# A change to a kernel

A Trainium2 kernel in Tile for eight cores. Each change is traced through the code before it is run; then its result is given, and at the end why.

## The reference

~~~python
import numpy as np
import jax
import jax.numpy as jnp
def _softmax(x, axis=-1):
    return jax.nn.softmax(x, axis=axis)
def _gelu(x):
    return jax.nn.gelu(x, approximate=True)
def _silu(x):
    return jax.nn.silu(x)
def _sigmoid(x):
    return jax.nn.sigmoid(x)
def _layernorm(x, axis=-1, eps=1e-05):
    m = jnp.mean(x, axis=axis, keepdims=True)
    v = jnp.var(x, axis=axis, keepdims=True)
    return (x - m) / jnp.sqrt(v + eps)
def _scatter_add(tgt, idx, src, axis=0):
    return tgt.at[idx].add(src)
def _segment_sum(src, seg, n):
    return jax.ops.segment_sum(src, seg, n)
kernel_name = 'mk_macaron_d1_jaxref_r8_fd63cd'
def setup_float32(seed: int=0):
    np.random.seed(seed)
    _w = jnp.asarray
    def _L0_attn_setup():
        import jax, jax.numpy as jnp
        import numpy as np
        B, N, D = (2, 256, 128)
        H, FD, HD = (16, 16, 64)
        ENC = 64
        EPS = 1e-12
        RD = 4.0
        RRD = 2.0
        R2 = float(np.sqrt(2.0))
        def taylor_exp(x):
            x2 = (x[..., :, None] * x[..., None, :]).reshape(*x.shape[:-1], FD * FD) / R2
            return jnp.concatenate([jnp.ones_like(x[..., :1]), x / RRD, x2 / RD], axis=-1)
        key = jax.random.key(0)
        ks = jax.random.split(key, 7)
        s = 1.0 / np.sqrt(D)
        x = jax.random.normal(ks[0], (B, N, D), dtype=jnp.float32)
        Wq = jax.random.normal(ks[1], (H * FD, D), dtype=jnp.float32) * s
        Wk = jax.random.normal(ks[2], (H * FD, D), dtype=jnp.float32) * s
        Wv = jax.random.normal(ks[3], (H * HD, D), dtype=jnp.float32) * s
        Wk_enc = jax.random.normal(ks[4], (H * FD, D), dtype=jnp.float32) * s
        Wv_enc = jax.random.normal(ks[5], (H * HD, D), dtype=jnp.float32) * s
        Wout = jax.random.normal(ks[6], (D, H * HD), dtype=jnp.float32) * s
        return {'x': x, 'Wq': Wq, 'Wk': Wk, 'Wv': Wv, 'Wk_enc': Wk_enc, 'Wv_enc': Wv_enc, 'Wout': Wout}
    _L0_attn_in = _L0_attn_setup()
    def _L0_ffn_setup():
        import jax, jax.numpy as jnp
        import numpy as np
        from math import ceil
        CAPACITY_FACTOR = 2.0
        MIN_CAPACITY = 4
        key = jax.random.key(0)
        ks = jax.random.split(key, 4)
        B, S, D, Di, E = (4, 256, 128, 512, 8)
        x = jax.random.normal(ks[0], (B, S, D), dtype=jnp.float32)
        Wr = jax.random.normal(ks[1], (D, E), dtype=jnp.float32) * D ** (-0.5)
        W1 = jax.random.normal(ks[2], (E, D, Di), dtype=jnp.float32) * D ** (-0.5)
        b1 = jnp.zeros((E, Di), dtype=jnp.float32)
        W2 = jax.random.normal(ks[3], (E, Di, D), dtype=jnp.float32) * Di ** (-0.5)
        b2 = jnp.zeros((E, D), dtype=jnp.float32)
        return {'x': x, 'Wr': Wr, 'W1': W1, 'b1': b1, 'W2': W2, 'b2': b2}
    _L0_ffn_in = _L0_ffn_setup()
    _d = {'L0_attn_x': _L0_attn_in['x'], 'L0_attn_Wq': _L0_attn_in['Wq'], 'L0_attn_Wk': _L0_attn_in['Wk'], 'L0_attn_Wv': _L0_attn_in['Wv'], 'L0_attn_Wk_enc': _L0_attn_in['Wk_enc'], 'L0_attn_Wv_enc': _L0_attn_in['Wv_enc'], 'L0_attn_Wout': _L0_attn_in['Wout'], 'L0_ffn_Wr': _L0_ffn_in['Wr'], 'L0_ffn_W1': _L0_ffn_in['W1'], 'L0_ffn_b1': _L0_ffn_in['b1'], 'L0_ffn_W2': _L0_ffn_in['W2'], 'L0_ffn_b2': _L0_ffn_in['b2']}
    _x0 = _d['L0_attn_x']
    _d['L0_attn_x'] = jax.random.normal(jax.random.fold_in(jax.random.key(0), 1), (16, 256, 128), dtype=_x0.dtype)
    del _x0
    return _d
def reference_float32(L0_attn_x, L0_attn_Wq, L0_attn_Wk, L0_attn_Wv, L0_attn_Wk_enc, L0_attn_Wv_enc, L0_attn_Wout, L0_ffn_Wr, L0_ffn_W1, L0_ffn_b1, L0_ffn_W2, L0_ffn_b2):
    def _L0_attn_ref(x, Wq, Wk, Wv, Wk_enc, Wv_enc, Wout):
        import jax, jax.numpy as jnp
        import numpy as np
        B, N, D = (2, 256, 128)
        H, FD, HD = (16, 16, 64)
        ENC = 64
        EPS = 1e-12
        RD = 4.0
        RRD = 2.0
        R2 = float(np.sqrt(2.0))
        def taylor_exp(x):
            x2 = (x[..., :, None] * x[..., None, :]).reshape(*x.shape[:-1], FD * FD) / R2
            return jnp.concatenate([jnp.ones_like(x[..., :1]), x / RRD, x2 / RD], axis=-1)
        b, n, _ = x.shape
        q = (x @ Wq.T).reshape(b, n, H, FD).transpose(0, 2, 1, 3)
        k = (x @ Wk.T).reshape(b, n, H, FD).transpose(0, 2, 1, 3)
        v = (x @ Wv.T).reshape(b, n, H, HD).transpose(0, 2, 1, 3)
        x_enc = x[:, :ENC]
        k_enc = (x_enc @ Wk_enc.T).reshape(b, ENC, H, FD).transpose(0, 2, 1, 3)
        v_enc = (x_enc @ Wv_enc.T).reshape(b, ENC, H, HD).transpose(0, 2, 1, 3)
        k_enc_f = taylor_exp(k_enc)
        q_f = taylor_exp(q)
        k_f = taylor_exp(k)
        A_qk = jnp.einsum('bhnd,bhmd->bhnm', q_f, k_f)
        A_qk = jnp.tril(A_qk)
        y1 = jnp.einsum('bhnm,bhme->bhne', A_qk, v)
        A_qk2 = jnp.einsum('bhnd,bhmd->bhnm', q_f, k_enc_f)
        y2 = jnp.einsum('bhnm,bhme->bhne', A_qk2, v_enc)
        k_state = k_enc_f.sum(axis=2, keepdims=True) + jnp.cumsum(k_f, axis=2)
        z = 1.0 / ((q_f * k_state).sum(axis=-1) + EPS)
        out = (y1 + y2) * z[..., None]
        out = out.transpose(0, 2, 1, 3).reshape(b, n, H * HD)
        return out @ Wout.T
    def _L0_ffn_ref(x, Wr, W1, b1, W2, b2):
        import jax, jax.numpy as jnp
        import numpy as np
        from math import ceil
        CAPACITY_FACTOR = 2.0
        MIN_CAPACITY = 4
        B, S, D = x.shape
        E = Wr.shape[1]
        N = B * S
        k = max(MIN_CAPACITY, ceil(N * CAPACITY_FACTOR / E))
        xt = x.reshape(N, D)
        scores = jax.nn.softmax(xt @ Wr, axis=-1)
        G, idx = jax.lax.top_k(scores.T, k)
        X_in = xt[idx]
        h = jax.nn.gelu(jnp.einsum('ekd,edh->ekh', X_in, W1) + b1[:, None, :], approximate=False)
        X_e = jnp.einsum('ekh,ehd->ekd', h, W2) + b2[:, None, :]
        contrib = (G[..., None] * X_e).reshape(E * k, D)
        out = jnp.zeros((N, D), dtype=x.dtype).at[idx.reshape(-1)].add(contrib)
        return out.reshape(B, S, D)
    x = L0_attn_x
    x = x + 0.5 * _L0_ffn_ref(_layernorm(x, axis=-1), L0_ffn_Wr, L0_ffn_W1, L0_ffn_b1, L0_ffn_W2, L0_ffn_b2)
    x = x + _L0_attn_ref(_layernorm(x, axis=-1), L0_attn_Wq, L0_attn_Wk, L0_attn_Wv, L0_attn_Wk_enc, L0_attn_Wv_enc, L0_attn_Wout)
    x = x + 0.5 * _L0_ffn_ref(_layernorm(x, axis=-1), L0_ffn_Wr, L0_ffn_W1, L0_ffn_b1, L0_ffn_W2, L0_ffn_b2)
    return x
_drawn_inputs = setup_float32
def setup_float32(seed=0):
    import zlib
    import numpy as np
    out = dict(_drawn_inputs(seed))
    spreads = {'L0_ffn_b1': (0.0, 0.1), 'L0_ffn_b2': (0.0, 0.1)}
    factors = {}
    for name, (base, spread) in spreads.items():
        noise = np.random.default_rng([zlib.crc32(name.encode()), seed]).standard_normal(out[name].shape)
        drawn = base * np.exp(spread * noise) if base else spread * noise
        out[name] = jnp.asarray(drawn.astype(out[name].dtype))
    for name, factor in factors.items():
        out[name] = (out[name] * factor).astype(out[name].dtype)
    return out
def setup_inputs():
    return {k: jnp.asarray(v).astype(jnp.bfloat16) for k, v in setup_float32(0).items()}
def reference(**inputs):
    out = reference_float32(**{k: v.astype(jnp.float32) for k, v in inputs.items()})
    return jax.tree.map(lambda v: v.astype(jnp.bfloat16), out)
~~~

## The kernel

This version passes the check below.

~~~python
from contextlib import nullcontext
import numpy as np
import ml_dtypes
import concourse.bass as bass
from concourse import mybir
from concourse.libnrt import ArmIdentity, PhysicalAddress, get_dma_mask_from_physical
F32 = mybir.dt.float32
BF16 = mybir.dt.bfloat16
F16 = mybir.dt.float16
ACTF = mybir.ActivationFunctionType
ALU = mybir.AluOpType
AX = mybir.AxisListType
GROUPS = [list(range(8))]
NT = 16
ROUNDS = 5
HP = 400
PH = 1
ACTX = (3,5,7,9,10)
CAP = 1024
VT0 = (0,0,1,0)
def input_shard_spec():
    c8 = ("core_a", "core_b", "hbm")
    return {"L0_attn_x": (c8, None, None), "L0_attn_Wq": (c8, None), "L0_attn_Wk": (c8, None), "L0_attn_Wk_enc": (c8, None),
            "L0_attn_Wv": (c8, None), "L0_attn_Wv_enc": (c8, None), "L0_attn_Wout": (None, c8)}
def _consts():
    bf = ml_dtypes.bfloat16
    p = np.arange(128)
    t = p % NT
    dif = np.eye(128)
    dif[127, :] -= 1.0
    cb = np.concatenate([np.eye(128), dif], 1).astype(np.float32).astype(bf)
    offs = [(t + 1) / 17.0 ** (r + 1) for r in range(ROUNDS)] + [0.0 * t]
    selt = (t[:, None] == np.arange(NT + 1)[None, :])
    upd = np.zeros((128, ROUNDS, NT + 1))
    for r in range(ROUNDS):
        upd[:, r, :NT] = -(17.0 ** -(r + 1))
        upd[:, r, NT] = NT * 17.0 ** -(r + 1) + offs[r + 1] - (offs[r] if r else 0.0)
    msk = np.stack([(p // 16) % 2 == 0, (p // 16) % 2 == 1], 1)
    cf = np.concatenate([np.eye(128), offs[0][:, None], msk, selt, upd.reshape(128, -1)], 1).astype(np.float32)
    return cb, cf
class Pump:
    def __init__(self):
        self.q = []
    def add(self, gen):
        self.q.append([gen, 0])
    def slot(self):
        for it in list(self.q):
            if it[1] > 0:
                it[1] -= 1
                continue
            try:
                n = next(it[0])
                it[1] = (n or 1) - 1
            except StopIteration:
                self.q.remove(it)
    def drain(self):
        while self.q:
            for it in self.q:
                it[1] = 0
            self.slot()
def kernel(tc, ins, outs):
    nc = tc.nc
    x_in = ins["L0_attn_x"]
    out = outs[0]
    V, S, G, T = nc.vector, nc.scalar, nc.gpsimd, nc.tensor
    with tc.sbuf_pool(name="cst", bufs=1) as cp, tc.sbuf_pool(name="wk", bufs=2) as wp, \
            tc.psum_pool(name="ps", bufs=2) as pp:
        def px_t(dt=F32, name="px"):
            return pp.tile([128, 512], dt, name=name, tag="px", bufs=2)
        def one(dt=F32, name="one"):
            return pp.tile([128, 512 if dt == F32 else 1024], dt, name=name, tag="one", bufs=2)
        def big(name="big"):
            return pp.tile([128, 512], F32, name=name, tag="big", bufs=3)
        def aux(dt=F32, name="aux"):
            return pp.tile([128, 512 if dt == F32 else 1024], dt, name=name, tag="aux", bufs=1)
        cb_, cf_ = _consts()
        xb = cp.tile([128, 4, 128], BF16, name="xb")
        nc.sync.dma_start(out=xb[:], in_=x_in[:, :, :].rearrange("b (c p) d -> p (b c) d", p=128))
        cb = cp.tile([128, 256], BF16, name="cb")
        S.dma_start(out=cb[:], in_=nc.inline_tensor(cb_, name="c_b")[:, :])
        wr = cp.tile([128, 8], BF16, name="wr")
        S.dma_start(out=wr[:], in_=ins["L0_ffn_Wr"][:, :])
        S.preload_act_table_set("gelu_and_others")
        cf = cp.tile(list(cf_.shape), F32, name="cf")
        nc.sync.dma_start(out=cf[:], in_=nc.inline_tensor(cf_, name="c_f")[:, :])
        w1 = cp.tile([128, 8, 512], BF16, name="w1")
        w1p = cp.tile([128, 8, 512], BF16, name="w1p")
        w2 = cp.tile([128, 8, 4, 128], BF16, name="w2")
        w1r = cp.tile([128, 6, 512], BF16, name="w1r")
        w1rs = ins["L0_ffn_W1"][:, 127:128, :].rearrange("e d h -> d e h").to_broadcast([128, 8, 512])
        w1s = ins["L0_ffn_W1"][:, :, :].rearrange("e d h -> d e h")
        w2s = ins["L0_ffn_W2"][:, :, :].rearrange("e (p c) d -> p e c d", c=4)
        nc.sync.dma_start(out=w1[:, 0:2], in_=w1s[:, 0:2])
        nc.sync.dma_start(out=w1p[127:128, :, :], in_=ins["L0_ffn_b1"][:, :])
        nc.sync.dma_start(out=w1[:, 2:4], in_=w1s[:, 2:4])
        wnat = cp.tile([128, 4, 128], BF16, name="wnat")
        for j, k in enumerate(("Wv", "Wv_enc", "Wout")):
            nc.sync.dma_start(out=wnat[:, j, :], in_=ins["L0_attn_" + k][:, :])
        for j, k in enumerate(("Wq", "Wk", "Wk_enc")):
            nc.sync.dma_start(out=wnat[32 * j:32 * j + 32, 3, :], in_=ins["L0_attn_" + k][:, :])
        nc.sync.dma_start(out=w2[:, 0:2], in_=w2s[:, 0:2])
        nc.sync.dma_start(out=w1r[:, 0:2], in_=w1rs[:, 2:4])
        nc.sync.dma_start(out=w1[:, 4:8], in_=w1s[:, 4:8])
        nc.sync.dma_start(out=w2[:, 2:4], in_=w2s[:, 2:4])
        nc.sync.dma_start(out=w1r[:, 2:6], in_=w1rs[:, 4:8])
        nc.sync.dma_start(out=w2[:, 4:8], in_=w2s[:, 4:8])
        identb, dif = cb[:, 0:128], cb[:, 128:256]
        identf = cf[:, 0:128]
        thr0 = cf[:, 128:129]
        mska = cf[:, 129:131]
        NU = ROUNDS * (NT + 1)
        warm = cp.tile([128, 512], BF16, name="warm")
        V.memset(warm[:], 1.0)
        nhalf = cp.tile([128, 4], F32, name="nhalf")
        V.memset(nhalf[:], -0.5)
        nones = cp.tile([128, 128], F32, name="nones")
        V.memset(nones[:], -1.0 / 128)
        hib = {}
        for f in (1, 2):
            for b in range(2):
                h = cp.tile([128, 2, 128], BF16, name="hi%d%d" % (f, b))
                G.memset(h[:, :, 127:128], 1.0)
                hib[f, b] = h
        gbp = [cp.tile([128, 128], BF16, name="gbp%d" % f) for f in range(2)]
        for f in range(2):
            G.memset(gbp[f][:], 0.0)
        def prep_w1(e, eng):
            p = px_t(name="pw")
            T.matmul(p[:], lhsT=dif, rhs=w1[:, e, :], start=True, stop=True)
            if eng is S:
                S.copy(w1p[0:127, e, :], p[0:127, :])
            else:
                V.tensor_copy(w1p[0:127, e, :], p[0:127, :])
        def sub_w1(e, ne):
            V.tensor_tensor(w1p[0:127, e:e + ne, :], w1[0:127, e:e + ne, :], w1r[0:127, e - 2:e - 2 + ne, :], ALU.subtract)
        def eng_last(eng):
            return [i for i in nc.cur_bb.bb.instructions if i.engine == eng][-1]
        def dve_last():
            return [i for i in nc.cur_bb.bb.instructions if i.engine == mybir.EngineType.DVE][-1]
        last = {}
        def stats(x, nm, b):
            st = wp.tile([128, 2, 6], F32, name=nm + "st", tag="st", bufs=2)
            mv = wp.tile([128, 2, 2], F32, name=nm + "mv", tag="mv", bufs=4)
            for k in range(2):
                V.bn_stats(st[:, k, :], x[:, 2 * b + k, :])
            for k in range(2):
                V.bn_aggr(mv[:, k, :], st[:, k, :])
            ve = wp.tile([128, 2], F32, name=nm + "ve", tag="ve", bufs=2)
            V.tensor_scalar(ve[:], mv[:, :, 1], 1e-5, None, ALU.add)
            rs = wp.tile([128, 2], F32, name=nm + "rs", tag="rs", bufs=4)
            last["pow"] = G.tensor_tensor(rs[:], ve[:], nhalf[:, 0:2], ALU.pow).ins
            return mv, rs
        def hi_of(x, nm, b, mv, rs, eng=None):
            hi = hib[1 if nm == "f1" else 2, b]
            for k in range(2):
                (eng or V).tensor_scalar(hi[:, k, 0:127], x[:, 2 * b + k, 0:127], mv[:, k, 0:1], rs[:, k:k + 1], ALU.subtract, ALU.mult)
            return hi
        def hi_T(hi, hiT, b):
            pt = one(BF16, name="pt")
            for k in range(2):
                T.transpose(pt[:, k * 128:(k + 1) * 128], hi[:, k, :], identb)
            V.tensor_copy(hiT[:, b * 256:(b + 1) * 256], pt[:, 0:256])
        def xhat1(x, nm, b, mv, rs, hiT):
            hi_T(hi_of(x, nm, b, mv, rs), hiT, b)
        wrc = cp.tile([128, 8], F32, name="wrc")
        def scores(nm, pl, b0, nb, rss, sc, scr):
            raw = pl.rearrange("p (b e) -> p b e", e=8)
            mx = wp.tile([128, nb], F32, name=nm + "mx", tag="mx", bufs=2)
            V.tensor_reduce(mx[:], raw, AX.X, ALU.max)
            lg = wp.tile([128, nb, 8], F32, name=nm + "lg", tag="lg", bufs=2)
            V.tensor_tensor(lg[:], raw, mx[:, :, None].to_broadcast([128, nb, 8]), ALU.subtract)
            for j, rs in enumerate(rss):
                V.tensor_tensor(lg[:, 2 * j:2 * j + 2], lg[:, 2 * j:2 * j + 2], rs[:, :, None].to_broadcast([128, 2, 8]), ALU.mult)
            th = wp.tile([128, nb, 8], F32, name=nm + "th", tag="th", bufs=2)
            S.activation(th[:], lg[:], ACTF.Tanh, scale=-0.5)
            V.tensor_scalar(th[:], th[:], 1.0, None, ALU.add)
            V.reciprocal(th[:], th[:])
            V.tensor_scalar(th[:], th[:], 2.0, -1.0, ALU.mult, ALU.add)
            sm = wp.tile([128, nb], F32, name=nm + "sm", tag="sm", bufs=2)
            V.tensor_reduce(sm[:], th[:], AX.X, ALU.add)
            V.reciprocal(sm[:], sm[:])
            for j in range(nb // 2):
                V.tensor_tensor(scr[:, b0 + 2 * j:b0 + 2 * j + 2], th[:, 2 * j:2 * j + 2, :, None].to_broadcast([128, 2, 8, NT]),
                                sm[:, 2 * j:2 * j + 2, None, None].to_broadcast([128, 2, 8, NT]), ALU.mult)
            V.tensor_tensor(sc[:, b0:b0 + nb, :], th[:],
                            sm[:, :, None].to_broadcast([128, nb, 8]), ALU.mult)
        def keyrep(nm, scr, kb, b):
            kT = one(name="kT")
            for k in range(2):
                T.transpose(kT[:, k * 128:(k + 1) * 128], scr[:, 2 * b + k].rearrange("p e t -> p (e t)"), identf)
            (S.copy if nm == "f2" and b == 0 else V.tensor_copy)(kb[:, b * 256:(b + 1) * 256], kT[:, 0:256])
        def pool_last():
            return [i for i in nc.cur_bb.bb.instructions if i.engine == mybir.EngineType.Pool][-1]
        def search(nm, sc, kb, gates, wait1, wait2):
            fi = 0 if nm == "f1" else 1
            if nm == "f1":
                yield 2
                with tc.issue_after([i for i in nc.cur_bb.bb.instructions if i.engine == mybir.EngineType.PE][-1]):
                    keyrep("f1", scr, kb1, 0)
                    keyrep("f1", scr, kb1, 1)
            vals = cp.tile([128, 512], F32, name=nm + "vals")
            with tc.collective(replica_groups=GROUPS, shared_outs=[vals[:]], sems=1) as cc:
                inc = cc.remote_dma_broadcast_einops(vals[:], kb[:], remote_sem=cc.sems[0],
                                                     rearrange="R (S t) n -> S (R t) n")
                cc.wait_inc(cc.sems[0], inc, acquire=[vals[:]])
            if nm == "f1":
                late_dmas()
                gather_weights()
            yield wait1
            upd = upds[fi]
            thr = thr0
            def count(thr):
                junk = wp.tile([128, 512], BF16, name=nm + "junk", tag="junk")
                cnt = wp.tile([128, 1], F16, name=nm + "cnt", tag="cnt")
                cnt_ins[0] = V.tensor_scalar(junk[:], vals[:], thr, None, ALU.is_ge, ALU.add, accum_out=cnt[:])
                return cnt
            cnt_ins = [None]
            n0 = len(nc.cur_bb.bb.instructions)
            with tc.issue_after(last["evac"]):
                cnt = count(thr)
            last["hold"] = [i for i in nc.cur_bb.bb.instructions[n0:] if i.engine == mybir.EngineType.DVE][0]
            if True:
                for r in range(ROUNDS):
                    pc = aux(name="pc")
                    yield 2 if r or nm == "f1" else 1
                    with tc.issue_after(eng_last(mybir.EngineType.PE)):
                        T.matmul(pc[:, 0:NT + 1], lhsT=cnt[:, 0:1].to_broadcast([128, 128]), rhs=selt[:], start=True, stop=True)
                    if nm == "f2" and r < PH:
                        last["pehold"] = eng_last(mybir.EngineType.PE)
                    if r:
                        V.tensor_tensor(upd[:, r, NT:NT + 1], thr, upd[:, r, NT:NT + 1], ALU.add)
                    jk = wp.tile([128, NT + 1], F32, name=nm + "jk", tag="jk")
                    thrt = wp.tile([128, 1], F32, name=nm + "thr", tag="thr", bufs=3)
                    V.scalar_tensor_tensor(jk[:], pc[:, 0:NT + 1], CAP - 0.5, upd[:, r, :], ALU.is_lt, ALU.mult, accum_out=thrt[:])
                    thr = thrt[:, 0:1]
                    if r + 1 < ROUNDS:
                        cnt = count(thr)
            lov = thrt
            trecv = wp.tile([128, 8, 1], F32, name=nm + "trecv", tag="trecv")
            with tc.collective(replica_groups=GROUPS, shared_outs=[trecv[:]], sems=1) as cc:
                inc = cc.remote_dma_broadcast_einops(trecv[:], lov[:], remote_sem=cc.sems[0],
                                                     repeat="R p f -> S p R f")
                cc.wait_inc(cc.sems[0], inc, acquire=[trecv[:]])
            yield wait2
            yield from hp(gating(nm, fi, trecv, sc, gates))
        def gating(nm, fi, trecv, sc, gates):
            g = wp.tile([128, 4, 8], F32, name=nm + "g", tag="g")
            with tc.issue_after(last["evac"]):
                V.tensor_tensor(g[:], sc[:], trecv[:].rearrange("p r f -> p f r").to_broadcast([128, 4, 8]), ALU.is_ge)
            gf = wp.tile([128, 4, 8], F32, name=nm + "gf", tag="gf")
            V.scalar_tensor_tensor(gf[:], g[:], 0.5, sc[:], ALU.mult, ALU.mult)
            gb = gbp[fi]
            last["hold"] = V.tensor_copy(gb[:, 0:32], gf[:].rearrange("p b e -> p (b e)")).ins
            yield 1
            pg = aux(BF16, name="pg")
            with tc.issue_after(eng_last(mybir.EngineType.PE)):
                T.transpose(pg[:, 0:128], gb[:], identb)
            last["pehold"] = eng_last(mybir.EngineType.PE)
            gates["gf"] = gf
            for b in range(2):
                dg = wp.tile([128, 16, 128], BF16, name=nm + "dg", tag="dg%d" % b, bufs=1)
                gv = gf[:, 2 * b:2 * b + 2, :].rearrange("p k e -> p (k e)")
                nv, na = (0, 8) if b else (8, 0)
                if nm == "f1":
                    nv, na = (0, 0) if b else (7, 0)
                G.affine_select(dg[:, nv:16 - na, :], gv[:, nv:16 - na, None].to_broadcast([128, 16 - nv - na, 128]), [[0, 16 - nv - na], [1, 128]],
                                ALU.is_equal, 0.0, base=0, channel_multiplier=-1)
                for j in range(16 - na, 16):
                    S.activation(dg[:, j, :], identb, ACTF.Copy, scale=gv[:, j:j + 1])
                for j in range(nv):
                    V.tensor_scalar(dg[:, j, :], identb, gv[:, j:j + 1], None, ALU.mult)
                    if b == 0 and j == (6 if nm == 'f1' else 2):
                        gT = wp.tile([128, 128], BF16, name=nm + "gT", tag="gT")
                        V.tensor_copy(gT[:], pg[:, 0:128])
                        gates["gT"] = gT
                yield 2
                gates["dg%d" % b] = dg
        def hp(gen):
            while True:
                with tc.high_priority(offset=HP):
                    try:
                        n = next(gen)
                    except StopIteration:
                        return
                yield n
        def combine(nm, b, gates, xes, x, x_out):
            while "dg%d" % b not in gates or len(xes[b]) < 8:
                yield 1
            pa = (aux if b else one)(name="pa")
            T.matmul(pa[:, 0:256], lhsT=gates["gT"][:], rhs=b2bd[:, b * 256:(b + 1) * 256],
                     start=True, stop=False, skip_group_check=True)
            dg = gates["dg%d" % b]
            for e in range(8):
                for k in range(2):
                    T.matmul(pa[:, k * 128:(k + 1) * 128], lhsT=dg[:, k * 8 + e, :], rhs=xes[b][e][:, k * 128:(k + 1) * 128],
                             start=False, stop=e == 7, skip_group_check=True)
            last["pehold"] = eng_last(mybir.EngineType.PE)
            last["hold"] = V.tensor_tensor(x_out[:, 2 * b:2 * b + 2, :].rearrange("p b d -> p (b d)"), pa[:, 0:256],
                                           x[:, 2 * b:2 * b + 2, :].rearrange("p b d -> p (b d)"), ALU.add).ins
        units = [(b, e) for b in range(2) for e in range(8)]
        def ffn_main(nm, hiT, xes, pump, hook=None, pre=None):
            ph = {}
            hs = {}
            def w1m(u):
                b, e = units[u]
                if hook:
                    hook(u)
                h = wp.tile([128, 4, 256], BF16, name=nm + "h", tag="h", bufs=3)
                hold = last.pop("pehold", None)
                for cc in range(2):
                    p = big()
                    for c in range(2):
                        with tc.issue_after(hold) if hold is not None else nullcontext():
                          T.matmul(p[:, c * 256:(c + 1) * 256], lhsT=w1p[:, e, 2 * cc + c::4], rhs=hiT[:, b * 256:(b + 1) * 256],
                                 start=True, stop=True)
                    S.activation(h[:, 2 * cc:2 * cc + 2].rearrange("p c t -> p (c t)"), p[:], ACTF.Gelu)
                hs[u] = h
            w1m(0)
            if pre:
                pre()
            for u in range(16):
                b, e = units[u]
                if u + 1 < 16:
                    w1m(u + 1)
                pump.slot()
                h = hs.pop(u)
                px = px_t()
                for k in range(2):
                    for c in range(4):
                        T.matmul(px[:, k * 128:(k + 1) * 128], lhsT=h[:, c, k * 128:(k + 1) * 128], rhs=w2[:, e, c, :],
                                 start=(c == 0), stop=(c == 3))
                xe = wp.tile([128, 256], BF16, name=nm + "xe", tag="xe", bufs=16)
                if nm == "f2" and u in ACTX:
                    S.copy(xe[:], px[:, 0:256])
                else:
                    with tc.issue_after(last["hold"]) if last.get("hold") is not None else nullcontext():
                        last["evac"] = V.tensor_copy(xe[:], px[:, 0:256]).ins
                    last["hold"] = None
                xes[b].append(xe)
                pump.slot()
        def zero(t, sl=None):
            ap = t[:].bitcast(F32)
            G.memset(ap, 0.0)
        b2bd = cp.tile([128, 512], BF16, name="b2bd")
        zero(b2bd)
        def late_dmas():
            with tc.issue_after(pool_last()):
                zero(qpt[1])
                for e in every:
                    G.memset(e[:].rearrange("p r d -> p (r d)").bitcast(F32), 0.0)
            for b in range(4):
                nc.sync.dma_start(out=b2bd[8 * b:8 * b + 8, b * 128:(b + 1) * 128], in_=ins["L0_ffn_b2"][:, :])
        every = [cp.tile([128, 8, 256], BF16, name="every%d" % b) for b in range(2)]
        vt = cp.tile([128, 4, 16, 65], BF16, name="vt")
        vbdt = cp.tile([128, 2080], BF16, name="vbd")
        vbd = vbdt[:].rearrange("p (b r s e) -> p b r s e", b=2, r=8, s=2)
        G.memset(vt[:, :, :, 64:65], 1.0)
        zero(vbdt)
        for s in range(2):
            G.memset(vbd[64 * s:64 * s + 64, :, :, s, 64:65], 1.0)
        x1 = cp.tile([128, 4, 128], F32, name="x1")
        x2 = cp.tile([128, 4, 128], F32, name="x2")
        x3 = cp.tile([128, 4, 128], BF16, name="x3")
        hiT1 = cp.tile([128, 512], BF16, name="hiT1")
        hiT2 = cp.tile([128, 512], BF16, name="hiT2")
        xT = cp.tile([128, 512], F32, name="xT")
        xTb = cp.tile([128, 512], BF16, name="xTb")
        wr3 = cp.tile([128, 3, 8], BF16, name="wr3")
        wrt = cp.tile([128, 8], F32, name="wrt")
        sc1 = cp.tile([128, 4, 8], F32, name="sc1")
        sc2 = cp.tile([128, 4, 8], F32, name="sc2")
        kb1 = cp.tile([128, 512], F32, name="kb1")
        scr = cp.tile([128, 4, 8, NT], F32, name="scr")
        kb2 = cp.tile([128, 512], F32, name="kb2")
        selt = cp.tile([128, NT + 1], F16, name="selt")
        upds = [cp.tile([128, ROUNDS, NT + 1], F32, name="upd%d" % f) for f in range(2)]
        wrf = cp.tile([128, 8], F32, name="wrf")
        def dummy(n):
            for _ in range(n):
                T.matmul(pwm[:, 0:512], lhsT=warm[:, 0:128], rhs=warm[:], start=True, stop=True)
        pwm = big(name="pwm")
        with tc.manual_schedule(engines={mybir.EngineType.PE, mybir.EngineType.DVE, mybir.EngineType.Activation}):
            dummy(6)
            st0 = stats(xb, "f1", 0)
            pt = one(BF16, name="ptx")
            for b in range(4):
                T.transpose(pt[:, b * 128:(b + 1) * 128], xb[:, b, :], identb)
            S.copy(xTb[:], pt[:, 0:512])
            V.tensor_copy(wrf[:], wr[:])
            st1 = stats(xb, "f1", 1)
            ps = one(name="pse")
            T.matmul(ps[:, 0:8], lhsT=nones[:], rhs=wrf[:], start=True, stop=True)
            prep_w1(0, S)
            V.tensor_tensor(wrc[:], ps[:, 0:8], wrf[:], ALU.add)
            V.tensor_copy(wr3[:, 0, :], wrc[:])
            V.tensor_tensor(wrt[:], wrc[:], wr3[:, 0, :], ALU.subtract)
            hi0 = hi_of(xb, "f1", 0, *st0)
            V.tensor_copy(wr3[:, 1, :], wrt[:])
            V.tensor_tensor(wr3[:, 2, :], wrt[:], wr3[:, 1, :], ALU.subtract)
            dummy(1)
            hi_T(hi0, hiT1, 0)
            pl = px_t(name="pl")
            for b in range(4):
                for j in range(3):
                    T.matmul(pl[:, b * 8:(b + 1) * 8], lhsT=xTb[:, b * 128:(b + 1) * 128], rhs=wr3[:, j, :], start=j == 0, stop=j == 2)
            prep_w1(1, S)
        with tc.issue_after(last["pow"]):
            G.tensor_copy(selt[:], cf[:, 131:132 + NT])
            for u in upds:
                G.tensor_copy(u[:].rearrange("p r j -> p (r j)"), cf[:, 132 + NT:132 + NT + NU])
        with tc.high_priority():
            scores("f1", pl[:, 0:32], 0, 4, [st0[1], st1[1]], sc1, scr)
        xhat1(xb, "f1", 1, *st1, hiT1)
        wmine = cp.tile([128, 480], BF16, name="wmine")
        wall = cp.tile([128, 8, 480], BF16, name="wall")
        wqk = cp.tile([128, 3, 256], BF16, name="wqk")
        def weights():
            yield 1
            p = one(BF16, name="pwt")
            for j in range(4):
                n = 96 if j == 3 else 128
                T.transpose(p[:, j * 128:j * 128 + n], wnat[0:n, j, :], identb[0:n, 0:n])
            V.tensor_copy(wmine[:], p[:, 0:480])
        def gather_weights():
            with tc.collective(replica_groups=GROUPS, shared_outs=[wall[:]], sems=1) as cc:
                inc = cc.remote_dma_broadcast_einops(wall[:], wmine[:], remote_sem=cc.sems[0], repeat="R p f -> S p R f")
                cc.wait_inc(cc.sems[0], inc, acquire=[wall[:]])
            G.tensor_copy(wqk[:].rearrange("p j (r c) -> p j r c", r=8), wall[:, :, 384:480].rearrange("p r (j c) -> p j r c", j=3))
        q3 = cp.tile([128, 2, 2, 3, 256], BF16, name="q3")
        qpt = [cp.tile([128, 6144], BF16, name="qpad%d" % b) for b in range(2)]
        qpad = [q[:].rearrange("p (g i s n) -> p g i s n", g=2, i=4, s=3) for q in qpt]
        with tc.issue_after(last["pow"]):
            zero(qpt[0])
        kT_ = cp.tile([128, 2, 2, 256], BF16, name="kT_")
        kez = cp.tile([128, 2, 2, 2, 64], BF16, name="kez")
        xaT = cp.tile([128, 512], BF16, name="xaT")
        x1p = cp.tile([128, 4, 128], F32, name="x1p")
        xt2s = {}
        def attn_in(b):
            mv, rs = stats(x1, "at", b)
            yield 2
            xa = wp.tile([128, 2, 128], BF16, name="xa", tag="hi", bufs=2)
            for k in range(2):
                V.tensor_scalar(xa[:, k, :], x1[:, 2 * b + k, :], mv[:, k, 0:1], rs[:, k:k + 1], ALU.subtract, ALU.mult)
            yield 1
            pt = one(BF16, name="pt")
            for k in range(2):
                T.transpose(pt[:, k * 128:(k + 1) * 128], xa[:, k, :], identb)
            xt = xaT[:, b * 256:(b + 1) * 256]
            V.tensor_copy(xt, pt[:, 0:256])
            xt2s[b] = xt2 = wp.tile([128, 2, 64], BF16, name="xt2", tag="xt2", bufs=2)
            V.tensor_copy(xt2[:], pt[:, None, 0:64].to_broadcast([128, 2, 64]))
            yield 1
            p = one(name="pq")
            for g in range(2):
                T.matmul(p[:, g * 256:(g + 1) * 256], lhsT=wqk[:, 0, g * 128:(g + 1) * 128], rhs=xt, start=True, stop=True)
            S.copy(q3[:, b, :, 2, :], p[:].rearrange("p (g n) -> p g n", g=2))
            p = one(name="pk_")
            for g in range(2):
                T.matmul(p[:, g * 256:(g + 1) * 256], lhsT=wqk[:, 1, g * 128:(g + 1) * 128], rhs=xt, start=True, stop=True)
            S.copy(kT_[:, b], p[:].rearrange("p (g n) -> p g n", g=2))
            p = one(name="pke")
            for g in range(2):
                T.matmul(p[:, g * 64:(g + 1) * 64], lhsT=wqk[:, 2, g * 128:(g + 1) * 128], rhs=xt[:, 0:64], start=True, stop=True)
            for s in range(2):
                S.activation(kez[:, b, :, s, :], p[:, 0:128].rearrange("p (g n) -> p g n", g=2), ACTF.Copy, scale=mska[:, s:s + 1])
            yield 1
            for s in range(2):
                V.tensor_scalar(q3[:, b, :, s, :], q3[:, b, :, 2, :], mska[:, s:s + 1], None, ALU.mult)
            for i in range(4):
                sl = slice(32 * i, 32 * i + 32)
                if b == 0:
                    dm = nc.sync.dma_start(out=qpad[b][sl, 1, i], in_=q3[sl, b, 1]).ins
                else:
                    dm = nc.sync.dma_start(out=qpad[b][sl, :, i], in_=q3[sl, b]).ins
            with tc.issue_after(dm):
                for n in range(2):
                    for c in range(2):
                        nc.sync.dma_start(out=x1p[64 * n:64 * n + 64, 2 * b + c, :], in_=x1[c::2, 2 * b + n, :])
        def attn_v(b):
            xt = xaT[:, b * 256:(b + 1) * 256]
            xt2 = xt2s[b]
            for hf in range(2):
                yield 1
                for k in range(2):
                    p = one(name="pv")
                    T.matmul(p[:], lhsT=xt[:, k * 128:(k + 1) * 128], rhs=wall[:, 4 * hf:4 * hf + 4, 0:128], start=True, stop=True)
                    f = S.copy if b or VT0[2 * hf + k] else V.tensor_copy
                    f(vt[:, 2 * b + k, hf * 8:hf * 8 + 8, 0:64], p[:].rearrange("p (h d) -> p h d", d=64))
                p = one(name="pve")
                T.matmul(p[:], lhsT=xt2[:].rearrange("p s n -> p (s n)"), rhs=wall[:, 4 * hf:4 * hf + 4, 128:256], start=True, stop=True)
                for s in range(2):
                    f = S.copy if s else V.tensor_copy
                    f(vbd[64 * s:64 * s + 64, b, hf * 4:hf * 4 + 4, s, 0:64],
                      p[64 * s:64 * s + 64, :].rearrange("p (r s e) -> p r s e", s=2, e=64)[:, :, s, :])
                vready.add((b, hf))
        ready, vready = set(), set()
        ynT = [cp.tile([128, 8, 2, 128], BF16, name="ynT%d" % b) for b in range(2)]
        def attn_S(b, pr):
            g, i = divmod(pr, 4)
            q, kk, ke = qpad[b][:, g, i], kT_[:, b, g], kez[:, b, g]
            if pr < 4 and b == 0:
                sl = slice(32 * i, 32 * i + 32)
                q, kk, ke = q3[sl, b, g], kT_[sl, b, g], kez[sl, b, g]
            P = wp.tile([128, 1024], BF16, name="P", tag="P", bufs=4)
            ps = big(name="psx")
            T.matmul(ps[:], lhsT=kk[:, 0:128], rhs=q[:, 0:2, :].rearrange("p s n -> p (s n)"), start=True, stop=True)
            S.activation(P[:, 0:512], ps[:], ACTF.Square, scale=0.25, bias=1.0)
            ps = big(name="psy")
            pv = ps[:].rearrange("p (s n) -> p s n", s=2)
            T.matmul(pv[:, :, 0:128], lhsT=kk[:, 128:256], rhs=q[:, 0:2, 128:256], start=True, stop=True)
            T.matmul(pv[:, :, 128:256], lhsT=ke.rearrange("p s n -> p (s n)"),
                     rhs=q[:, 2, :].rearrange("p (s n) -> p s n", s=2), start=True, stop=True)
            S.activation(P[:, 512:1024], ps[:], ACTF.Square, scale=0.25, bias=1.0)
            V.tensor_scalar(P[:], P[:], 1.0, None, ALU.add)
            dv = P[:].rearrange("p (j n) -> p j n", j=4)[:, :, 0:128]
            G.affine_select(dv, dv, [[0, 4], [1, 128]], ALU.is_ge, 0.0, base=0, channel_multiplier=-1)
            return P
        def attn_AV(b, pr, P):
            py = px_t(name="py")
            va = vt[:, 2 * b, 2 * pr:2 * pr + 2, :]
            vc = vt[:, 2 * b + 1, 2 * pr:2 * pr + 2, :]
            ve = vbd[:, b, pr].rearrange("p h e -> p (h e)")
            T.matmul(py[:, 0:130], lhsT=P[:, 640:768], rhs=ve, start=True, stop=False, skip_group_check=True)
            for s in range(2):
                T.matmul(py[:, s * 65:s * 65 + 65], lhsT=P[:, s * 256:s * 256 + 128], rhs=va[:, s, :], start=False, stop=s == 1,
                         skip_group_check=True)
            T.matmul(py[:, 130:260], lhsT=P[:, 896:1024], rhs=ve, start=True, stop=False, skip_group_check=True)
            for s in range(2):
                o = py[:, 130 + s * 65:195 + s * 65]
                T.matmul(o, lhsT=P[:, s * 256 + 128:s * 256 + 256], rhs=va[:, s, :], start=False, stop=False, skip_group_check=True)
                T.matmul(o, lhsT=P[:, 512 + s * 256:640 + s * 256], rhs=vc[:, s, :], start=False, stop=s == 1, skip_group_check=True)
            yv = py[:, 0:260].rearrange("p (h e) -> p h e", e=65)
            zz = wp.tile([128, 4], F32, name="zz", tag="zz")
            V.tensor_scalar(zz[:], yv[:, :, 64], 2e-12, None, ALU.add)
            V.reciprocal(zz[:], zz[:])
            yn = wp.tile([128, 4, 64], BF16, name="yn", tag="yn", bufs=3)
            V.tensor_tensor(yn[:], yv[:, :, 0:64], zz[:, :, None].to_broadcast([128, 4, 64]), ALU.mult)
            return yn
        pyts = {}
        def attn_T(b, pr, yn):
            if pr % 2 == 0:
                pyts[b] = aux(BF16, name="pyt")
            pyt = pyts[b]
            o = (pr % 2) * 256
            for n in range(2):
                T.transpose(pyt[:, o + n * 128:o + (n + 1) * 128], yn[:, 2 * n:2 * n + 2, :].rearrange("p h e -> p (h e)"), identb)
            if pr % 2:
                (S.copy if pr % 4 == 3 else V.tensor_copy)(ynT[b][:, pr - 1:pr + 1].rearrange("p r n t -> p (r n t)"), pyt[:, 0:512])
        def attn_out(b):
            po = one(name="po")
            for n in range(2):
                for pr in range(8):
                    T.matmul(po[:, n * 128:(n + 1) * 128], lhsT=ynT[b][:, pr].rearrange("p n t -> p (n t)")[:, n::2], rhs=wall[:, pr, 256:384], start=pr == 0, stop=pr == 7)
            V.tensor_tensor(x2[:, 2 * b:2 * b + 2, :].rearrange("p b d -> p (b d)"), po[:, 0:256],
                            x1p[:, 2 * b:2 * b + 2, :].rearrange("p b d -> p (b d)"), ALU.add)
        f2s = {}
        def ffn2_in(b):
            mv, rs = stats(x2, "f2", b)
            f2s[b] = rs
            pt = one(name="ptf")
            for k in range(2):
                T.transpose(pt[:, k * 128:(k + 1) * 128], x2[:, 2 * b + k, :], identf)
            S.copy(xT[:, b * 256:(b + 1) * 256], pt[:, 0:256])
            return mv, rs
        def ffn2_hi(b, mv, rs):
            hi = hi_of(x2, "f2", b, mv, rs)
            hi_T(hi, hiT2, b)
        def ffn2_key(b):
            pl = one(name="pl2")
            for k in range(2):
                T.matmul(pl[:, k * 8:(k + 1) * 8], lhsT=xT[:, (2 * b + k) * 128:(2 * b + k + 1) * 128], rhs=wrc[:], start=True, stop=True)
            scores("f2", pl[:, 0:16], 2 * b, 2, [f2s[b]], sc2, scr)
        pump = Pump()
        xes1 = [[], []]
        gates1 = {}
        def hook1(u):
            e = {0: 2, 1: 3, 3: 4, 4: 5, 5: 6, 6: 7}.get(u)
            if e:
                with tc.issue_after(dve_last()):
                    sub_w1(e, 1)
        def att_prep(b):
            cmb = combine("f1", b, gates1, xes1, xb, x1)
            yield from cmb if b else hp(cmb)
            yield from hp(attn_in(b))
            ready.add(b)
            yield 1
            yield from attn_v(b)
        pump.add(search("f1", sc1, kb1, gates1, 4, 4))
        pump.add(weights())
        pump.add(att_prep(0))
        pump.add(att_prep(1))
        ffn_main("f1", hiT1, xes1, pump, hook1)
        while 0 not in ready:
            pump.slot()
        seq = [(b, pr) for b in range(2) for pr in range(8)]
        Ps, yns = {}, {}
        def f2prep0():
            m0 = ffn2_in(0)
            yield 2
            with tc.issue_after(dve_last()):
                hi = hi_of(x2, "f2", 0, *m0)
            yield 1
            hi_T(hi, hiT2, 0)
        def step(t):
            if t < len(seq):
                b, pr = seq[t]
                while b not in ready:
                    pump.slot()
                with tc.high_priority(offset=HP) if t < 3 else nullcontext():
                    Ps[t] = attn_S(b, pr)
            if 0 <= t - 2 < len(seq):
                b, pr = seq[t - 2]
                while (b, pr // 4) not in vready:
                    pump.slot()
                yns[t - 2] = attn_AV(b, pr, Ps.pop(t - 2))
            if 0 <= t - 4 < len(seq):
                b, pr = seq[t - 4]
                attn_T(b, pr, yns.pop(t - 4))
                if (b, pr) == (0, 7):
                    attn_out(0)
                    pump.add(f2prep0())
        for t in range(len(seq)):
            step(t)
            pump.slot()
        pump.drain()
        m1 = hi = None
        xes2 = [[], []]
        gates2 = {}
        def tail():
            nonlocal m1, hi
            for t in range(len(seq), len(seq) + 4):
                step(t)
                if t == len(seq):
                    ffn2_key(0)
            attn_out(1)
            keyrep("f2", scr, kb2, 0)
            m1 = ffn2_in(1)
            ffn2_key(1)
            hi = hi_of(x2, "f2", 1, *m1)
            pump.add(f2bg())
            pump.add(hp(finish(0)))
        def f2bg():
            yield 6
            hi_T(hi, hiT2, 1)
            yield 5
            keyrep("f2", scr, kb2, 1)
            yield from search("f2", sc2, kb2, gates2, 4, 4)
        ov = out[:, :, :].rearrange("(r b) (p c) d -> p r b (c d)", p=128, b=2)
        def finish(b):
            yield from combine("f2", b, gates2, xes2, x2, x3)
        ffn_main("f2", hiT2, xes2, pump, pre=tail)
        pump.drain()
        pump.add(finish(1))
        pump.drain()
        phys = {}
        for k in range(128):
            phys[ArmIdentity(k, n=128).logical] = k
        with tc.collective(replica_groups=GROUPS, shared_outs=[e[:] for e in every], sems=2) as cc:
            for arm in tc.SwitchCoreId([mybir.EngineType.Pool], n=128):
                r = arm.logical % 8
                root = phys[arm.logical - r]
                pa_ = PhysicalAddress.from_phys(root)
                for b in range(2):
                    cc.remote_dma(every[b][:, r, :], x3[:, 2 * b:2 * b + 2, :].rearrange("p b d -> p (b d)"),
                                  remote_sem=cc.sems[b], pid=pa_.pnc, routing_id=pa_.rid,
                                  dma_engine_mask=get_dma_mask_from_physical(arm.pa.phys, root))
                if r == 0:
                    for b in range(2):
                        inc = sum(bin(get_dma_mask_from_physical(phys[arm.logical + q], root)).count("1") for q in range(8))
                        cc.wait_inc(cc.sems[b], inc, acquire=[every[b][:]])
        for b in range(2):
            nc.sync.dma_start(out=ov[:, :, b], in_=every[b][:])
~~~

## The check

Each version is built for the chip and then run in the instruction-level simulator with its race detector on. The run must end, and the outputs must be finite and agree with the reference within bounds. A version can fail by a data race, a semaphore race, a deadlock, NaN or inf, wrong values, a read of memory that it has not written, or a refusal by the build. The simulator fills memory that was never written with NaN and refuses most reads of bytes that still belong to an earlier tile. Tile gives a tile its slot at its first write; tiles of one tag take their slots in the order in which the code first writes them, while other ready work may be reordered; a deadlock over slots is found when the kernel is built.

## Change 1, to the kernel above

~~~diff
--- before.py
+++ after.py
@@ -15,7 +15,7 @@
 ROUNDS = 5
 HP = 400
 PH = 1
-ACTX = (3,5,7,9,10)
+ACTX = (3,5,7,9)
 CAP = 1024
 VT0 = (0,0,1,0)
 def input_shard_spec():
@@ -269,7 +269,7 @@
                     S.activation(dg[:, j, :], identb, ACTF.Copy, scale=gv[:, j:j + 1])
                 for j in range(nv):
                     V.tensor_scalar(dg[:, j, :], identb, gv[:, j:j + 1], None, ALU.mult)
-                    if b == 0 and j == (6 if nm == 'f1' else 2):
+                    if b == 0 and j == (6 if nm == 'f1' else 7):
                         gT = wp.tile([128, 128], BF16, name=nm + "gT", tag="gT")
                         V.tensor_copy(gT[:], pg[:, 0:128])
                         gates["gT"] = gT
@@ -287,13 +287,13 @@
             while "dg%d" % b not in gates or len(xes[b]) < 8:
                 yield 1
             pa = (aux if b else one)(name="pa")
-            T.matmul(pa[:, 0:256], lhsT=gates["gT"][:], rhs=b2bd[:, b * 256:(b + 1) * 256],
-                     start=True, stop=False, skip_group_check=True)
             dg = gates["dg%d" % b]
             for e in range(8):
                 for k in range(2):
                     T.matmul(pa[:, k * 128:(k + 1) * 128], lhsT=dg[:, k * 8 + e, :], rhs=xes[b][e][:, k * 128:(k + 1) * 128],
-                             start=False, stop=e == 7, skip_group_check=True)
+                             start=e == 0, stop=False, skip_group_check=True)
+            T.matmul(pa[:, 0:256], lhsT=gates["gT"][:], rhs=b2bd[:, b * 256:(b + 1) * 256],
+                     start=False, stop=True, skip_group_check=True)
             last["pehold"] = eng_last(mybir.EngineType.PE)
             last["hold"] = V.tensor_tensor(x_out[:, 2 * b:2 * b + 2, :].rearrange("p b d -> p (b d)"), pa[:, 0:256],
                                            x[:, 2 * b:2 * b + 2, :].rearrange("p b d -> p (b d)"), ALU.add).ins
~~~

### Trace

1. Hunks, in order.
 - `ACTX` loses 10: in the second FFN, unit u=10 is evacuated by `V.tensor_copy` instead of `S.copy`, and passes through `last["hold"]` and `last["evac"]`. Touches tag `xe` (16 slots) and tag `px` (2 banks).
 - In `gating`, the f2 copy of `pg` into `gT` moves from j==2 to j==7. Touches tag `gT` and the single `aux` bank.
 - In `combine`, the bias matmul (256 columns of `pa`) moves from first to last. The expert loop now carries `start=e == 0, stop=False`, and the bias matmul `start=False, stop=True`.

2. Hunk 1: can moving u=10 close an ordering cycle? Slots are counted with two `pump.slot()` calls per unit, so unit u holds slots 2u and 2u+1. `f2bg` is added before slot 0. `yield 6` leads to `hi_T` at slot 6, `yield 5` to `keyrep` and the collective at slot 11, and wait1=4 to the first `count` at slot 15 (u=7). That sets `last["hold"]`.
 Unit 8 is not in `ACTX`; it consumes the hold and sets it to None. At u=10 the hold is therefore None and `nullcontext()` is taken. Rounds follow at slots 16, 18, 20, 22 and 24; wait2=4 puts gating at slot 28 (u=14), where `last["evac"]` is u=13's copy, as it was with 10 in the tuple. All edges point from earlier to later traced code.

3. Is the new operand at u=10 legal? The copy reads `px[:, 0:256]`, fp32 PSUM, and writes bf16 SBUF on VectorE, the same form as units 8 and 11. `xe` has 16 slots for 16 units. Nothing here fails.

4. Hunk 2: is j==7 reached when nm is f2 and b is 0? `nv, na = (0, 8) if b else (8, 0)` gives nv=8, so j runs 0..7 and the last trip makes `gT`. For f1, nv=7 and j==6 is reached as before. `gates["gT"]` is set before the `yield 2` and before `gates["dg0"]`, the key that `combine` tests, so no KeyError arises.

5. Does the later copy tangle the `aux` slot? `pg` holds the only `aux` bank until the `gT` copy reads it. `pa` for b=1 takes that bank at its first matmul, which is traced after the copy. The copy needs only `pg` and a `gT` slot, neither of which depends on `pa`. The bank passes on in code order, so this is a delay and not a deadlock.

6. Hunk 3: which bits does each start clear? `pa` is one fp32 bank (512 columns), and every matmul here has 128 output partitions, hence all four quadrants. The PSUM page of the Trainium skill states that a `first_mm` matmul clears the written-bits, not the data, over the entire 2 KiB bank on the quadrants written, whichever columns it writes.
 Running the loop:
 - e=0, k=0, start: all bits clear, columns 0:128 overwritten, their bits set.
 - e=0, k=1, start: all bits clear again, those of 0:128 included; columns 128:256 written and set.
 - e=1, k=0, no start: bits of 0:128 are clear, so the product overwrites expert 0's product instead of adding.
 - e=1, k=1, no start: bits are set, so it accumulates.

7. Do later trips repair it? At e=4 and e=7 both halves accumulate, and the bias matmul finds bits set on 0:256 and adds correctly. Columns 0:128 end as experts 1..7 plus bias. Expert 0's `dg[:, 0, :]` product is gone; columns 128:256 are complete.

8. Does other code with two starts per bank show that this is harmless? In `ffn_main`, `px` finishes all four c for k=0 before k=1 starts, and `attn_AV` finishes columns 0:130 before its second start. There the groups are sequential, while the new loop interleaves them. The old combine had one start covering both halves, so this loss was absent.

9. Would the build refuse the interleaved groups? Every matmul in `combine` carries `skip_group_check=True`, which asks that the group check be skipped. The skill says the chip raises no error for a second start, only wrong numbers.

10. Is the loss large? Each expert takes about a quarter of the tokens (capacity 2N/8). For those tokens in the k=0 sequences, 2b=0 and 2, 0.5·gate·expert output vanishes from `x1`, then again from `x3`. Attention and the second routing also read the damaged `x1`. All values remain finite, since the overwriting data are real products.

11. Weighing: hunks 1 and 2 close on the slot count and on nv=8. The double start in `combine` is certain on every schedule, because TensorE matmuls complete in program order. The forecast is finite but wrong outputs; the remaining doubt is how wide the bounds of the check are.

Verdict before the run: it gives wrong values (chance of passing: 4 in 100).

### Result

The version gave wrong values.

~~~text
AssertionError: relative error 7.141193e-02 > 2e-2
assert 0.07141193216730288 < 0.02
~~~

## Trying a fix

Steps 6 and 7 found this fault: `start=e == 0` fires for k=0 and again for k=1, so expert 0's product in columns 0:128 of `pa` is lost, which gives the relative error 7.141193e-02 against 2e-2. One start must cover the bank, with the bias matmul still last.

~~~diff
--- before.py
+++ after.py
@@ -292,5 +292,5 @@
                 for k in range(2):
                     T.matmul(pa[:, k * 128:(k + 1) * 128], lhsT=dg[:, k * 8 + e, :], rhs=xes[b][e][:, k * 128:(k + 1) * 128],
-                             start=e == 0, stop=False, skip_group_check=True)
+                             start=e == 0 and k == 0, stop=False, skip_group_check=True)
             T.matmul(pa[:, 0:256], lhsT=gates["gT"][:], rhs=b2bd[:, b * 256:(b + 1) * 256],
                      start=False, stop=True, skip_group_check=True)
~~~

Only e=0, k=0 now clears the bits. The k=1 product finds columns 128:256 clear and overwrites; every later expert and the bias accumulate, so both halves hold eight experts plus bias. No tile or slot is added. The remaining risk is that the simulator treats a first write without start as illegal, or that the moved bias or `gT` copy hides a second fault. Steps 2 to 5 make that small. Chance of passing: 93 in 100.

The patched version passed the check.

The run confirms that one start, at e=0, k=0, suffices in the simulator; the patched version was not run on a chip. It cures the fault, adds no order and keeps all three hunks, the bias matmul still last. "One start must cover the bank" is too strong: finishing one half, its experts and its share of the bias, before the other half's start would do as well.

## Why change 1 failed

The deciding rule is on the Trainium skill's PSUM page: a starting matmul clears the written-bits, not the data, of the entire bank on the quadrants it writes. Before the change a single start, on the 256-column bias matmul issued first, protected both halves.

On a chip (not run) the result would be wrong as well: the skill gives the clearing and the overwrite as measured on trn2, with no error raised.

The trace in hindsight. The forecast and the cause were right. Step 6 decided it by running e=0 and e=1 over both halves; steps 7 and 8 recount correctly, and so do step 2's slots (15, 16 to 24 by twos, 28).

Step 10 is false in "the k=0 sequences". Chunk `2 * b + k` holds the first 128 tokens of each sequence in the first FFN when k is 0, and after the `x1[c::2, 2 * b + n, :]` copies the even tokens in the second. Its claim that the second routing also read the damaged `x1` is false too: routing reads `x2`, which carries the damage through `x1p` and attention.

The result settles the doubt about the bounds. Step 9 rested on the flag's name; the version did get past the build. No step named a second fault, and the patched version, which changes only the start flag and keeps hunks 1 and 2, showed none.

To carry over. When the start flag moves from one matmul over all the used columns of a PSUM bank to matmuls on parts of them, run the loop by hand: after each start, the next non-starting matmul on another part in the same quadrants whose sum has begun will overwrite it, a trailing bias included.
